# A change to a kernel

A Trainium2 kernel in Tile. Each change is traced through the code before it is run; then its result is given, and at the end why.

## The inputs

From the reference program:

~~~python
kernel_name = 'mk_conv_attn_hybrid_d2_conv_nchw256_7828d5'
~~~

The reference program's inputs, by name, type and shape:

~~~text
x: float32 [8, 256, 32, 32]
L0_conv_w_qkv: float32 [256, 1536]
L0_conv_b_qkv: float32 [1536]
L0_conv_w_out: float32 [512, 256]
L0_conv_b_out: float32 [256]
L1_attn_W: float32 [256, 256]
L1_ffn_router_w: float32 [8, 256]
L1_ffn_w1: float32 [8, 256, 256]
L1_ffn_b1: float32 [8, 256]
L1_ffn_w2: float32 [8, 256, 256]
L1_ffn_b2: float32 [8, 256]
~~~

## The kernel

This version passes the check below.

~~~python
from contextlib import ExitStack
import concourse.bass as bass
import concourse.tile as tile
from concourse import mybir
from concourse.bass import ts
from concourse.masks import make_identity
from concourse._compat import with_exitstack
from concourse.ap import dram_disjoint_views
F32 = mybir.dt.float32
I32 = mybir.dt.int32
AF = mybir.ActivationFunctionType
ALU = mybir.AluOpType
AX = mybir.AxisListType
@with_exitstack
def kernel_body(
    ctx: ExitStack,
    tc: tile.TileContext,
    x: bass.AP,
    w_qkv: bass.AP,
    b_qkv: bass.AP,
    w_out: bass.AP,
    b_out: bass.AP,
    W: bass.AP,
    router_w: bass.AP,
    w1: bass.AP,
    b1: bass.AP,
    w2: bass.AP,
    b2: bass.AP,
    out: bass.AP,
):
    nc = tc.nc
    P = 128
    B, C, S = x.shape
    E, D, FF = w1.shape
    INNER = w_out.shape[0]
    DK = 64
    SCALE = DK ** (-0.5)
    NCC = C // P
    NT = S // P
    NH2 = S // 512
    NPAIR = INNER // P
    NFC = FF // P
    GROUPS = [[0, 1, 2, 3], [4, 5, 6], [7]]
    WROW = NCC * FF + NFC * D + NFC + D
    NWB = 3
    dram = ctx.enter_context(tc.tile_pool(name="dram", bufs=1, space=bass.MemoryType.DRAM))
    const = ctx.enter_context(tc.tile_pool(name="const", bufs=1))
    one = ctx.enter_context(tc.tile_pool(name="one", bufs=1))
    two = ctx.enter_context(tc.tile_pool(name="two", bufs=2))
    four = ctx.enter_context(tc.tile_pool(name="four", bufs=4))
    small = ctx.enter_context(tc.tile_pool(name="small", bufs=6))
    rowp = ctx.enter_context(tc.tile_pool(name="rowp", bufs=6))
    keep = ctx.enter_context(tc.tile_pool(name="keep", bufs=6))
    ps_big = ctx.enter_context(tc.tile_pool(name="ps_big", bufs=3, space=bass.MemoryType.PSUM))
    ps_acc = ctx.enter_context(tc.tile_pool(name="ps_acc", bufs=2, space=bass.MemoryType.PSUM))
    def big(name):
        return ps_big.tile([P, 1024], F32, tag="big", name=name)
    def acc(name):
        return ps_acc.tile([P, 512], F32, tag="acc", name=name)
    def load_x(b):
        xT = two.tile([P, NCC, S], F32, tag="xT", name=f"xT_{b}")
        nc.sync.dma_start(xT, x[b].rearrange("(cc p) s -> p cc s", p=P))
        return xT
    wqkv = const.tile([P, NCC, 3, INNER], F32, name="wqkv")
    w_src = w_qkv.rearrange("(cc p) (h t d) -> p cc t h d", p=P, t=3, d=DK)
    for t in range(3):
        for cc in range(NCC):
            nc.sync.dma_start(
                wqkv[:, cc, t, :].rearrange("p (h d) -> p h d", d=DK), w_src[:, cc, t]
            )
    next_x = load_x(0)
    b_src = b_qkv.rearrange("(h t d) -> t h d", t=3, d=DK)
    b_rows = four.tile([NPAIR, 2, P], F32, tag="xb", name="b_rows")
    for t in range(2):
        nc.sync.dma_start(
            b_rows[:, t, :].rearrange("g (h d) -> g h d", d=DK),
            b_src[t].rearrange("(g h) d -> g h d", h=2),
        )
    b_v = const.tile([P, INNER], F32, name="b_v")
    nc.sync.dma_start(
        b_v.rearrange("p (h d) -> p h d", d=DK), b_src[2].partition_broadcast(P)
    )
    wo = const.tile([P, NPAIR, C], F32, name="wo")
    nc.sync.dma_start(wo, w_out.rearrange("(g p) c -> p g c", p=P))
    b_o = const.tile([P, C], F32, name="b_o")
    nc.sync.dma_start(b_o, b_out.partition_broadcast(P))
    W_rows = two.tile([P, NCC, D], F32, tag="tr", name="W_rows")
    nc.gpsimd.dma_start(W_rows, W.rearrange("(ec p) d -> p ec d", p=P))
    r_rows = four.tile([E, D], F32, tag="hb", name="r_rows")
    nc.gpsimd.dma_start(r_rows, router_w)
    b1_rows = four.tile([E * NFC, P], F32, tag="vs", name="b1_rows")
    nc.gpsimd.dma_start(b1_rows, b1.rearrange("e (fc p) -> (e fc) p", p=P))
    ident = const.tile([P, P], F32, name="ident")
    make_identity(nc, ident)
    rank = const.tile([P, NT, E], F32, name="rank")
    for e in range(E):
        nc.gpsimd.memset(rank[:, :, e : e + 1], float(E - e))
    e_iota = const.tile([P, E], F32, name="e_iota")
    nc.gpsimd.iota(
        e_iota, [[1, E]], base=0, channel_multiplier=0, allow_small_or_imprecise_dtypes=True
    )
    NBMAX = max(2 * len(g) * NT + E - 1 for g in GROUPS)
    b_iota = const.tile([P, NBMAX], F32, name="b_iota")
    nc.gpsimd.iota(
        b_iota, [[1, NBMAX]], base=0, channel_multiplier=0, allow_small_or_imprecise_dtypes=True
    )
    p_iota = const.tile([P, 1], F32, name="p_iota")
    nc.gpsimd.iota(
        p_iota, [[1, 1]], base=0, channel_multiplier=1, allow_small_or_imprecise_dtypes=True
    )
    ones = const.tile([P, P], F32, name="ones")
    nc.gpsimd.memset(ones, 1.0)
    before = const.tile([P, P], F32, name="before")
    nc.gpsimd.affine_select(
        before,
        ones,
        pattern=[[1, P]],
        base=0,
        channel_multiplier=-1,
        compare_op=ALU.is_gt,
        fill=0.0,
    )
    later = const.tile([P, E, NT], F32, name="later")
    nc.gpsimd.memset(later, 1.0)
    nc.gpsimd.memset(later[:, :, 0:1], 0.0)
    zero = const.tile([P, 2 * D], F32, name="zero")
    nc.gpsimd.memset(zero, 0.0)
    wpack = dram.tile([E * P, WROW], F32, name="wpack")
    wp = wpack.rearrange("(e p) c -> e p c", p=P)
    for dc in range(NCC):
        nc.gpsimd.dma_start(
            wp[:, :, ts(dc, FF)], w1.rearrange("e (dc p) f -> dc e p f", p=P)[dc]
        )
    for fc in range(NFC):
        at = NCC * FF
        nc.gpsimd.dma_start(
            wp[:, :, at + fc * D : at + (fc + 1) * D],
            w2.rearrange("e (fc p) d -> fc e p d", p=P)[fc],
        )
    at = NCC * FF + NFC * D + NFC
    for e in range(E):
        nc.gpsimd.dma_start(wp[e, :, at : at + D], b2[e].partition_broadcast(P))
    wbs = [const.tile([P, WROW], F32, name=f"wb_{i}") for i in range(NWB)]
    ps = acc("ps_bqk")
    for t in range(2):
        nc.tensor.transpose(ps[:, ts(t, NPAIR)], b_rows[:, t, :], ident[:NPAIR, :NPAIR])
    b_qk = const.tile([P, 2, NPAIR], F32, name="b_qk")
    nc.vector.tensor_copy(b_qk.rearrange("p t g -> p (t g)"), ps[:, : 2 * NPAIR])
    ps = acc("ps_W")
    for ec in range(NCC):
        for dc in range(NCC):
            nc.tensor.transpose(
                ps[:, dc * D + ec * P : dc * D + (ec + 1) * P], W_rows[:, ec, ts(dc, P)], ident
            )
    WT = const.tile([P, NCC, D], F32, name="WT")
    nc.vector.tensor_copy(WT.rearrange("p dc e -> p (dc e)"), ps)
    ps = acc("ps_r")
    for dc in range(NCC):
        nc.tensor.transpose(ps[:, ts(dc, E)], r_rows[:, ts(dc, P)], ident[:E, :E])
    rT = const.tile([P, NCC, E], F32, name="rT")
    nc.vector.tensor_copy(rT.rearrange("p dc e -> p (dc e)"), ps[:, : NCC * E])
    ps = acc("ps_b1")
    nc.tensor.transpose(ps[:, : E * NFC], b1_rows, ident[: E * NFC, : E * NFC])
    b1T = const.tile([P, E * NFC], F32, name="b1T")
    nc.vector.tensor_copy(b1T, ps[:, : E * NFC])
    at = NCC * FF + NFC * D
    nc.sync.dma_start(
        wpack.rearrange("(e p) c -> p e c", p=P)[:, :, at : at + NFC],
        b1T.rearrange("p (e fc) -> p e fc", fc=NFC),
    )
    def bcast(t, n):
        return t.unsqueeze(2).to_broadcast([P, NT, n])
    def layer_norm(t, dst, eps, name):
        mv = small.tile([P, NT, 2], F32, tag="mv", name=f"mv_{name}")
        for i in range(NT):
            st = small.tile([P, nc.vector.BN_STATS_DIM], F32, tag="st", name=f"st_{name}_{i}")
            nc.vector.bn_stats(st, t[:, i, :])
            nc.vector.bn_aggr(mv[:, i, :], st)
        rstd = small.tile([P, NT], F32, tag="rstd", name=f"rstd_{name}")
        nc.vector.tensor_scalar_add(rstd, mv[:, :, 1], eps)
        nc.scalar.activation(rstd, rstd, AF.Sqrt)
        nc.vector.reciprocal(rstd, rstd)
        for i in range(NT):
            nc.vector.tensor_scalar(
                dst[:, i, :], t[:, i, :], mv[:, i, 0:1], rstd[:, i : i + 1], ALU.subtract, ALU.mult
            )
    def to_channels(t, dst, name):
        for cc in range(NCC):
            pt = big(f"pt_{name}_{cc}")
            for i in range(NT):
                nc.tensor.transpose(pt[:, ts(i, P)], t[:, i, ts(cc, P)], ident)
            nc.vector.tensor_copy(dst[:, cc, :], pt)
    def project(b, xT, g, t):
        pq = big(f"pqk_{b}_{g}_{t}")
        for cc in range(NCC):
            for n in range(NH2):
                nc.tensor.matmul(
                    pq[:, ts(n, 512)],
                    wqkv[:, cc, t, ts(g, P)],
                    xT[:, cc, ts(n, 512)],
                    start=(cc == 0),
                    stop=(cc == NCC - 1),
                )
        dst = two.tile([P, S], F32, tag=f"qk{t}", name=f"qk{t}_{b}_{g}")
        nc.vector.tensor_scalar(
            dst, pq, b_qk[:, t, g : g + 1], SCALE if t == 0 else 1.0, ALU.add, ALU.mult
        )
        return dst
    def values(b, xT):
        v = one.tile([P, NT, INNER], F32, tag="v", name=f"v_{b}")
        for i in range(0, NT, 2):
            pv = big(f"pv_{b}_{i}")
            for j in range(2):
                for cc in range(NCC):
                    nc.tensor.matmul(
                        pv[:, ts(j, 512)],
                        xT[:, cc, ts(i + j, P)],
                        wqkv[:, cc, 2, :],
                        start=(cc == 0),
                        stop=(cc == NCC - 1),
                    )
            for j in range(2):
                nc.vector.tensor_add(v[:, i + j, :], pv[:, ts(j, 512)], b_v)
        return v
    def head_scores(b, g, j, q, k, v):
        sums = small.tile([P, 2], F32, tag="sums", name=f"sums_{b}_{g}_{j}")
        exps = []
        pss = []
        for h in range(2):
            pss.append(big(f"psc_{b}_{g}_{j}_{h}"))
        for n in range(NH2):
            for h in range(2):
                r = slice(h * DK, (h + 1) * DK)
                nc.tensor.matmul(
                    pss[h][:, ts(n, 512)], k[r, ts(j, P)], q[r, ts(n, 512)], start=True, stop=True
                )
        for h in range(2):
            nmax = small.tile([P, 1], F32, tag="nmax", name=f"nmax_{b}_{g}_{j}_{h}")
            nc.vector.tensor_reduce(nmax, pss[h], AX.X, ALU.max, negate=True)
            ex = four.tile([P, 1024], F32, tag="exps", name=f"ex_{b}_{g}_{j}_{h}")
            nc.scalar.activation(
                ex, pss[h], AF.Exp, bias=nmax, scale=1.0, accum_out=sums[:, h : h + 1]
            )
            exps.append(ex)
        rs = small.tile([P, 2], F32, tag="rs", name=f"rs_{b}_{g}_{j}")
        nc.vector.reciprocal(rs, sums)
        vs = four.tile([P, 2, DK], F32, tag="vs", name=f"vs_{b}_{g}_{j}")
        nc.vector.tensor_mul(
            vs,
            v[:, j, ts(g, P)].rearrange("p (h d) -> p h d", d=DK),
            rs.unsqueeze(2).to_broadcast([P, 2, DK]),
        )
        return exps, vs
    def head_values(j, exps, vs, po):
        for n in range(NH2):
            for h in range(2):
                nc.tensor.matmul(
                    po[n][h * DK : (h + 1) * DK, :],
                    vs[:, h, :],
                    exps[h][:, ts(n, 512)],
                    start=(j == 0),
                    stop=(j == NT - 1),
                )
    def layer0(b, xT):
        v = values(b, xT)
        res = one.tile([P, NPAIR, S], F32, tag="res", name=f"res_{b}")
        pending = None
        def finish(g, j, exps, vs, po):
            head_values(j, exps, vs, po)
            if j == NT - 1:
                for n in range(NH2):
                    nc.scalar.copy(res[:, g, ts(n, 512)], po[n])
        for g in range(NPAIR):
            q = project(b, xT, g, 0)
            k = project(b, xT, g, 1)
            po = None
            for j in range(NT):
                exps, vs = head_scores(b, g, j, q, k, v)
                if pending is not None:
                    finish(*pending)
                if po is None:
                    po = [acc(f"po_{b}_{g}_{n}") for n in range(NH2)]
                pending = (g, j, exps, vs, po)
        finish(*pending)
        t1 = two.tile([P, NT, C], F32, tag="t1", name=f"t1_{b}")
        for i in range(NT):
            pr = acc(f"pr_{b}_{i}")
            for g in range(NPAIR):
                nc.tensor.matmul(
                    pr[:, :C], res[:, g, ts(i, P)], wo[:, g, :], start=(g == 0), stop=False
                )
            for cc in range(NCC):
                nc.tensor.matmul(
                    pr[:, ts(cc, P)], xT[:, cc, ts(i, P)], ident, start=False, stop=(cc == NCC - 1)
                )
            nc.vector.tensor_add(t1[:, i, :], pr[:, :C], b_o)
        return t1
    def attend(b, t1):
        n1 = one.tile([P, NT, D], F32, tag="n", name=f"n1_{b}")
        layer_norm(t1, n1, 1e-5, f"a{b}")
        nT = one.tile([P, NCC, S], F32, tag="nT", name=f"nT_{b}")
        to_channels(n1, nT, f"n1_{b}")
        xa = one.tile([P, NCC, S], F32, tag="xa", name=f"xa_{b}")
        for ec in range(NCC):
            px = big(f"px_{b}_{ec}")
            for dc in range(NCC):
                for n in range(NH2):
                    nc.tensor.matmul(
                        px[:, ts(n, 512)],
                        WT[:, dc, ts(ec, P)],
                        nT[:, dc, ts(n, 512)],
                        start=(dc == 0),
                        stop=(dc == NCC - 1),
                    )
            nc.vector.tensor_copy(xa[:, ec, :], px)
        t2 = t1
        def scores(i):
            psc = big(f"ps1_{b}_{i}")
            for ec in range(NCC):
                for n in range(NH2):
                    nc.tensor.matmul(
                        psc[:, ts(n, 512)],
                        xa[:, ec, ts(i, P)],
                        nT[:, ec, ts(n, 512)],
                        start=(ec == 0),
                        stop=(ec == NCC - 1),
                    )
            nmax = small.tile([P, 1], F32, tag="nmax", name=f"nmax1_{b}_{i}")
            nc.vector.tensor_reduce(nmax, psc, AX.X, ALU.max, negate=True)
            ex = four.tile([P, 1024], F32, tag="exps", name=f"ex1_{b}_{i}")
            ssum = small.tile([P, 1], F32, tag="ssum", name=f"ssum_{b}_{i}")
            nc.scalar.activation(ex, psc, AF.Exp, bias=nmax, scale=1.0, accum_out=ssum)
            return ex, ssum
        def mix(i, ex, ssum):
            pt = big(f"pa_{b}_{i}")
            for m in range(NT):
                nc.tensor.transpose(pt[:, ts(m, P)], ex[:, ts(m, P)], ident)
            aT = two.tile([P, S], F32, tag="tr", name=f"aT_{b}_{i}")
            nc.vector.tensor_copy(aT, pt)
            py = acc(f"py_{b}_{i}")
            for m in range(NT):
                nc.tensor.matmul(
                    py[:, :D], aT[:, ts(m, P)], n1[:, m, :], start=(m == 0), stop=(m == NT - 1)
                )
            rs = small.tile([P, 1], F32, tag="rs1", name=f"rs1_{b}_{i}")
            nc.vector.reciprocal(rs, ssum)
            nc.vector.scalar_tensor_tensor(
                t2[:, i, :], py[:, :D], rs, t1[:, i, :], ALU.mult, ALU.add
            )
        pending = None
        for i in range(NT):
            now = (i, *scores(i))
            if pending is not None:
                mix(*pending)
            pending = now
        mix(*pending)
        return t2
    def gates(b, nT):
        pl = acc(f"pl_{b}")
        for i in range(NT):
            for dc in range(NCC):
                nc.tensor.matmul(
                    pl[:, ts(i, E)],
                    nT[:, dc, ts(i, P)],
                    rT[:, dc, :],
                    start=(dc == 0),
                    stop=(dc == NCC - 1),
                )
        def tmp(tag):
            return small.tile([P, NT, E], F32, tag=tag, name=f"{tag}_{b}", bufs=1)
        def col(tag):
            return small.tile([P, NT], F32, tag=tag, name=f"{tag}_{b}", bufs=1)
        pl3 = pl[:, : NT * E].rearrange("p (i e) -> p i e", e=E)
        m = col("g_m")
        nc.vector.tensor_reduce(m, pl3, AX.X, ALU.max)
        p = tmp("g_p")
        nc.vector.tensor_sub(p, pl3, bcast(m, E))
        nc.scalar.activation(p, p, AF.Exp)
        z = col("g_z")
        nc.vector.tensor_reduce(z, p, AX.X, ALU.add)
        nc.vector.reciprocal(z, z)
        nc.vector.tensor_mul(p, p, bcast(z, E))
        def first_of_max(src, tag):
            top, best = col(f"{tag}_top"), col(f"{tag}_best")
            hot = tmp(f"{tag}_hot")
            nc.vector.tensor_reduce(top, src, AX.X, ALU.max)
            nc.vector.tensor_tensor(hot, src, bcast(top, E), ALU.is_equal)
            nc.vector.tensor_mul(hot, hot, rank)
            nc.vector.tensor_reduce(best, hot, AX.X, ALU.max)
            nc.vector.tensor_tensor(hot, hot, bcast(best, E), ALU.is_equal)
            return top, hot
        top1, hot1 = first_of_max(p, "g_1")
        rest = tmp("g_rest")
        nc.vector.scalar_tensor_tensor(rest, hot1, -2.0, p, ALU.mult, ALU.add)
        top2, hot2 = first_of_max(rest, "g_2")
        total = col("g_total")
        nc.vector.tensor_add(total, top1, top2)
        nc.vector.tensor_scalar_max(total, total, 1e-12)
        nc.vector.reciprocal(total, total)
        gate = keep.tile([P, 2, NT], F32, tag="gate", name=f"gate_{b}")
        nc.vector.tensor_mul(gate[:, 0], top1, total)
        nc.vector.tensor_mul(gate[:, 1], top2, total)
        return gate, (hot1, hot2)
    class Group:
        def __init__(self, n, items):
            self.n, self.items = n, items
            self.cap = len(items) * S
            self.nb = 2 * len(items) * NT + E - 1
            self.rows = dram.tile([E * self.cap, D], F32, name=f"rows_{n}")
            self.views = dram_disjoint_views(self.rows, 2 * NT * len(items))
            self.y = dram.tile([self.nb * P, D], F32, name=f"y_{n}")
            self.sums = [dram.tile([P, NT, D], F32, name=f"sums_{b}") for b in items]
            self.counts = None
            self.kept = {}
            per = E * self.cap // (2 * P)
            for c in range(0, per, 32):
                nc.sync.dma_start(
                    self.rows.rearrange("(p c r) d -> p c (r d)", p=P, r=2)[:, c : c + 32],
                    zero.unsqueeze(1).to_broadcast([P, 32, 2 * D]),
                )
    def dispatch(b, t2, group):
        n2 = one.tile([P, NT, D], F32, tag="n", name=f"n2_{b}")
        layer_norm(t2, n2, 1e-5, f"f{b}")
        nT = one.tile([P, NCC, S], F32, tag="nT", name=f"n2T_{b}")
        to_channels(n2, nT, f"n2_{b}")
        gate, hots = gates(b, nT)
        def tmp(tag):
            return small.tile([P, NT, E], F32, tag=tag, name=f"{tag}_{b}", bufs=1)
        both = tmp("d_both")
        nc.vector.tensor_add(both, hots[0], hots[1])
        pc = acc(f"pc_{b}")
        flat = both.rearrange("p i e -> p (i e)")
        nc.tensor.matmul(pc[:, : NT * E], before, flat, start=True, stop=True)
        pn = acc(f"pn_{b}")
        nc.tensor.matmul(pn[:, : NT * E], ones, flat, start=True, stop=True)
        per = small.tile([P, E, NT], F32, tag="d_per", name=f"d_per_{b}", bufs=1)
        nc.vector.tensor_copy(per, pn[:, : NT * E].rearrange("p (i e) -> p e i", e=E))
        upto = small.tile([P, E, NT], F32, tag="d_upto", name=f"d_upto_{b}", bufs=1)
        nc.vector.tensor_tensor_scan(
            upto.rearrange("p e i -> p (e i)"),
            later.rearrange("p e i -> p (e i)"),
            per.rearrange("p e i -> p (e i)"),
            0.0,
            ALU.mult,
            ALU.add,
        )
        rows = tmp("d_rows")
        nc.vector.tensor_sub(rows.rearrange("p i e -> p e i"), upto, per)
        nc.vector.tensor_add(
            rows, rows, pc[:, : NT * E].rearrange("p (i e) -> p i e", e=E)
        )
        counts = keep.tile([P, E], F32, tag="counts", name=f"counts_{b}")
        if group.counts is None:
            nc.vector.tensor_copy(counts, upto[:, :, NT - 1])
        else:
            nc.vector.tensor_add(
                rows, rows, group.counts.unsqueeze(1).to_broadcast([P, NT, E])
            )
            nc.vector.tensor_add(counts, group.counts, upto[:, :, NT - 1])
        group.counts = counts
        kept = []
        for k in range(2):
            hot = hots[k]
            sel = tmp("d_sel")
            nc.vector.tensor_mul(sel, hot, rows)
            row = keep.tile([P, NT], F32, tag=f"row{k}", name=f"row{k}_{b}")
            nc.vector.tensor_reduce(row, sel, AX.X, ALU.add)
            nc.vector.tensor_mul(sel, hot, e_iota.unsqueeze(1).to_broadcast([P, NT, E]))
            exp = keep.tile([P, NT], F32, tag=f"exp{k}", name=f"exp{k}_{b}")
            nc.vector.tensor_reduce(exp, sel, AX.X, ALU.add)
            to = small.tile([P, NT], F32, tag="d_to", name=f"d_to_{b}_{k}", bufs=2)
            nc.vector.scalar_tensor_tensor(to, exp, float(group.cap), row, ALU.mult, ALU.add)
            at = small.tile([P, NT], I32, tag="d_at", name=f"d_at_{b}_{k}", bufs=2)
            nc.vector.tensor_copy(at, to)
            kept.append((row, exp, at))
        for i in range(NT):
            for k in range(2):
                at = kept[k][2]
                view = group.views[2 * (NT * group.items.index(b) + i) + k]
                nc.gpsimd.indirect_dma_start(
                    out=view[:, :],
                    out_offset=bass.IndirectOffsetOnAxis(ap=at[:, i : i + 1], axis=0),
                    in_=n2[:, i, :],
                    in_offset=None,
                )
        nc.gpsimd.tensor_add(t2, t2, n2)
        nc.sync.dma_start(group.sums[group.items.index(b)], t2)
        group.kept[b] = gate, [(row, exp) for row, exp, _ in kept]
    def plan(group):
        n, nb, cap = group.n, group.nb, group.cap
        counts = group.counts
        steps = cap // P
        def tmp(tag, shape, dtype=F32):
            return small.tile([P, *shape], dtype, tag=tag, name=f"{tag}_{n}", bufs=1)
        below = tmp("p_below", [E, steps])
        edge = tmp("p_edge", [steps])
        nc.vector.tensor_scalar_mul(edge, b_iota[:, :steps], float(P))
        nc.vector.tensor_tensor(
            below,
            counts.unsqueeze(2).to_broadcast([P, E, steps]),
            edge.unsqueeze(1).to_broadcast([P, E, steps]),
            ALU.is_gt,
        )
        blocks = tmp("p_blocks", [E])
        nc.vector.tensor_reduce(blocks, below, AX.X, ALU.add)
        ends = tmp("p_ends", [E])
        nc.vector.tensor_tensor_scan(ends, ones[:, :E], blocks, 0.0, ALU.mult, ALU.add)
        first = keep.tile([P, E], F32, tag="first", name=f"first_{n}", bufs=2)
        nc.vector.tensor_sub(first, ends, blocks)
        mine = tmp("p_mine", [nb, E])
        of = b_iota[:, :nb].unsqueeze(2).to_broadcast([P, nb, E])
        nc.vector.tensor_tensor(
            mine, of, ends.unsqueeze(1).to_broadcast([P, nb, E]), ALU.is_ge
        )
        e_of = tmp("p_e", [nb])
        nc.vector.tensor_reduce(e_of, mine, AX.X, ALU.add)
        nc.vector.tensor_scalar_min(e_of, e_of, float(E - 1))
        nc.vector.tensor_tensor(
            mine,
            e_of.unsqueeze(2).to_broadcast([P, nb, E]),
            e_iota.unsqueeze(1).to_broadcast([P, nb, E]),
            ALU.is_equal,
        )
        base = tmp("p_base", [E])
        nc.vector.tensor_scalar(base, first, -float(P), p_iota, ALU.mult, ALU.add)
        last = tmp("p_last", [E])
        nc.vector.tensor_scalar(last, counts, 1.0, -1.0, ALU.max, ALU.add)
        work = tmp("p_work", [nb, E])
        lo, hi = tmp("p_lo", [nb]), tmp("p_hi", [nb])
        for dst, src in ((lo, base), (hi, last)):
            nc.vector.tensor_mul(work, mine, src.unsqueeze(1).to_broadcast([P, nb, E]))
            nc.vector.tensor_reduce(dst, work, AX.X, ALU.add)
        nc.vector.scalar_tensor_tensor(lo, b_iota[:, :nb], float(P), lo, ALU.mult, ALU.add)
        nc.vector.tensor_tensor(lo, lo, hi, ALU.min)
        nc.vector.scalar_tensor_tensor(lo, e_of, float(cap), lo, ALU.mult, ALU.add)
        row_at = keep.tile([P, NBMAX], I32, tag="row_at", name=f"row_at_{n}", bufs=2)
        nc.vector.tensor_copy(row_at[:, :nb], lo)
        nc.vector.tensor_scalar(hi, e_of, float(P), p_iota, ALU.mult, ALU.add)
        same = tmp("p_same", [nb])
        nc.vector.tensor_tensor(
            same[:, NWB:], e_of[:, NWB:], e_of[:, : nb - NWB], ALU.is_equal
        )
        nc.vector.scalar_tensor_tensor(
            hi[:, NWB:], same[:, NWB:], float(E * P), hi[:, NWB:], ALU.mult, ALU.add
        )
        w_at = keep.tile([P, NBMAX], I32, tag="w_at", name=f"w_at_{n}", bufs=2)
        nc.vector.tensor_copy(w_at[:, :nb], hi)
        for b in group.items:
            gate, kept = group.kept[b]
            ats = []
            for k, (row, exp) in enumerate(kept):
                hot = small.tile([P, NT, E], F32, tag="d_sel", name=f"p_hot_{b}_{k}", bufs=1)
                nc.vector.tensor_tensor(
                    hot,
                    exp.unsqueeze(2).to_broadcast([P, NT, E]),
                    e_iota.unsqueeze(1).to_broadcast([P, NT, E]),
                    ALU.is_equal,
                )
                nc.vector.tensor_mul(
                    hot, hot, first.unsqueeze(1).to_broadcast([P, NT, E])
                )
                to = small.tile([P, NT], F32, tag="d_to", name=f"p_to_{b}_{k}", bufs=2)
                nc.vector.tensor_reduce(to, hot, AX.X, ALU.add)
                nc.vector.scalar_tensor_tensor(to, to, float(P), row, ALU.mult, ALU.add)
                at = keep.tile([P, NT], I32, tag=f"yat{k}", name=f"yat{k}_{b}")
                nc.vector.tensor_copy(at, to)
                ats.append(at)
            group.kept[b] = gate, ats
        return row_at, w_at
    def experts(group):
        n = group.n
        row_at, w_at = plan(group)
        def fetch(b):
            wb = wbs[b % NWB]
            nc.gpsimd.indirect_dma_start(
                out=wb[:, :],
                out_offset=None,
                in_=wpack[:, :],
                in_offset=bass.IndirectOffsetOnAxis(ap=w_at[:, b : b + 1], axis=0),
                bounds_check=E * P - 1,
                oob_is_err=False,
            )
            xr = rowp.tile([P, D], F32, tag="xr", name=f"xr_{n}_{b}")
            nc.gpsimd.indirect_dma_start(
                out=xr[:, :],
                out_offset=None,
                in_=group.rows[:, :],
                in_offset=bass.IndirectOffsetOnAxis(ap=row_at[:, b : b + 1], axis=0),
            )
            px = big(f"px_{n}_{b}")
            for dc in range(NCC):
                nc.tensor.transpose(px[:, ts(dc, P)], xr[:, ts(dc, P)], ident)
            xb = four.tile([P, NCC, P], F32, tag="xb", name=f"xb_{n}_{b}")
            nc.vector.tensor_copy(xb.rearrange("p c t -> p (c t)"), px[:, : NCC * P])
            return xb
        def hidden(b, xb):
            wb = wbs[b % NWB]
            ph = big(f"ph_{n}_{b}")
            for fc in range(NFC):
                for dc in range(NCC):
                    nc.tensor.matmul(
                        ph[:, ts(fc, P)],
                        wb[:, dc * FF + fc * P : dc * FF + (fc + 1) * P],
                        xb[:, dc, :],
                        start=(dc == 0),
                        stop=(dc == NCC - 1),
                    )
            hT = four.tile([P, NFC, P], F32, tag="hb", name=f"hb_{n}_{b}")
            at = NCC * FF + NFC * D
            for fc in range(NFC):
                nc.scalar.activation(
                    hT[:, fc, :],
                    ph[:, ts(fc, P)],
                    AF.Gelu,
                    bias=wb[:, at + fc : at + fc + 1],
                    scale=1.0,
                )
            return hT
        def collect(b, hT):
            wb = wbs[b % NWB]
            py = acc(f"pe_{n}_{b}")
            at = NCC * FF
            for fc in range(NFC):
                nc.tensor.matmul(
                    py[:, :D],
                    hT[:, fc, :],
                    wb[:, at + fc * D : at + (fc + 1) * D],
                    start=(fc == 0),
                    stop=(fc == NFC - 1),
                )
            at += NFC * D + NFC
            yb = four.tile([P, D], F32, tag="yb", name=f"yb_{n}_{b}")
            nc.vector.tensor_add(yb, py[:, :D], wb[:, at : at + D])
            nc.sync.dma_start(group.y[ts(b, P), :], yb)
        line = [None, None]
        for b in range(group.nb + 2):
            if line[1] is not None:
                collect(*line[1])
            line[1] = (line[0][0], hidden(*line[0])) if line[0] is not None else None
            line[0] = (b, fetch(b)) if b < group.nb else None
    def results(group):
        for b in group.items:
            gate, ats = group.kept[b]
            sums = group.sums[group.items.index(b)]
            total = one.tile([P, NT, D], F32, tag="n", name=f"o_{b}")
            nc.sync.dma_start(total, sums)
            for i in range(NT):
                for k in range(2):
                    yk = four.tile([P, D], F32, tag="yk", name=f"yk{k}_{b}_{i}")
                    nc.gpsimd.indirect_dma_start(
                        out=yk[:, :],
                        out_offset=None,
                        in_=group.y[:, :],
                        in_offset=bass.IndirectOffsetOnAxis(ap=ats[k][:, i : i + 1], axis=0),
                    )
                    nc.vector.scalar_tensor_tensor(
                        total[:, i, :],
                        yk,
                        gate[:, k, i : i + 1],
                        total[:, i, :],
                        ALU.mult,
                        ALU.add,
                    )
            for cc in range(NCC):
                pt = big(f"pout_{b}_{cc}")
                for i in range(NT):
                    nc.tensor.transpose(pt[:, ts(i, P)], total[:, i, ts(cc, P)], ident)
                oT = two.tile([P, S], F32, tag="tr", name=f"oT_{b}_{cc}")
                nc.vector.tensor_copy(oT, pt)
                nc.sync.dma_start(out[b, ts(cc, P), :], oT)
    groups = [Group(n, items) for n, items in enumerate(GROUPS)]
    waiting = []
    for b in range(B):
        group = next(g for g in groups if b in g.items)
        xT = next_x
        if b + 1 < B:
            next_x = load_x(b + 1)
        t1 = layer0(b, xT)
        t2 = attend(b, t1)
        dispatch(b, t2, group)
        for g in waiting:
            experts(g)
            results(g)
        waiting = [group] if b == group.items[-1] else []
    for g in waiting:
        experts(g)
        results(g)
_INS = [
    "x",
    "L0_conv_w_qkv",
    "L0_conv_b_qkv",
    "L0_conv_w_out",
    "L0_conv_b_out",
    "L1_attn_W",
    "L1_ffn_router_w",
    "L1_ffn_w1",
    "L1_ffn_b1",
    "L1_ffn_w2",
    "L1_ffn_b2",
]
def kernel(**inputs):
    import numpy as _np
    import concourse.bacc as _bacc
    from concourse.bass_utils import run_bass_kernel_spmd as _run
    nc = _bacc.Bacc("TRN2", target_bir_lowering=False, num_devices=1)
    shape = inputs["x"].shape
    flat = (shape[0], shape[1], shape[2] * shape[3])
    arrays, args = {}, []
    for name in _INS:
        a = _np.ascontiguousarray(inputs[name])
        if name == "x":
            a = a.reshape(flat)
        arrays[f"in_{name}_dram"] = a
        args.append(
            nc.dram_tensor(
                f"in_{name}_dram", a.shape, mybir.dt.from_np(a.dtype), kind="ExternalInput"
            ).ap()
        )
    args.append(nc.dram_tensor("out_0_dram", flat, F32, kind="ExternalOutput").ap())
    with tile.TileContext(nc) as tc:
        kernel_body(tc, *args)
    r = _run(nc, [arrays], core_ids=[0])
    return r.results[0]["out_0_dram"].reshape(shape)
~~~

## The check

Each version is built for the chip and then run in the instruction-level simulator with its race detector on. The run must end, and the outputs must be finite and agree with the reference within bounds. A version can fail by a data race, a semaphore race, a deadlock, NaN or inf, wrong values, a read of memory that it has not written, or a refusal by the build. The simulator fills memory that was never written with NaN and refuses most reads of bytes that still belong to an earlier tile. Tile gives a tile its slot at its first write; tiles of one tag take their slots in the order in which the code first writes them, while other ready work may be reordered; a deadlock over slots is found when the kernel is built.

## Change 1, to the kernel above

~~~diff
--- before.py
+++ after.py
@@ -40,7 +40,9 @@
     NH2 = S // 512
     NPAIR = INNER // P
     NFC = FF // P
-    GROUPS = [[0, 1, 2, 3], [4, 5, 6], [7]]
+    GROUPS = [list(range(B - 1)), [B - 1]]
+    R = 2
+    BR = R * P
     WROW = NCC * FF + NFC * D + NFC + D
     NWB = 3
     dram = ctx.enter_context(tc.tile_pool(name="dram", bufs=1, space=bass.MemoryType.DRAM))
@@ -49,8 +51,8 @@
     two = ctx.enter_context(tc.tile_pool(name="two", bufs=2))
     four = ctx.enter_context(tc.tile_pool(name="four", bufs=4))
     small = ctx.enter_context(tc.tile_pool(name="small", bufs=6))
-    rowp = ctx.enter_context(tc.tile_pool(name="rowp", bufs=6))
-    keep = ctx.enter_context(tc.tile_pool(name="keep", bufs=6))
+    rowp = ctx.enter_context(tc.tile_pool(name="rowp", bufs=3))
+    keep = ctx.enter_context(tc.tile_pool(name="keep", bufs=8))
     ps_big = ctx.enter_context(tc.tile_pool(name="ps_big", bufs=3, space=bass.MemoryType.PSUM))
     ps_acc = ctx.enter_context(tc.tile_pool(name="ps_acc", bufs=2, space=bass.MemoryType.PSUM))
     def big(name):
@@ -70,7 +72,7 @@
             )
     next_x = load_x(0)
     b_src = b_qkv.rearrange("(h t d) -> t h d", t=3, d=DK)
-    b_rows = four.tile([NPAIR, 2, P], F32, tag="xb", name="b_rows")
+    b_rows = two.tile([NPAIR, 2, P], F32, tag="xb", name="b_rows")
     for t in range(2):
         nc.sync.dma_start(
             b_rows[:, t, :].rearrange("g (h d) -> g h d", d=DK),
@@ -86,7 +88,7 @@
     nc.sync.dma_start(b_o, b_out.partition_broadcast(P))
     W_rows = two.tile([P, NCC, D], F32, tag="tr", name="W_rows")
     nc.gpsimd.dma_start(W_rows, W.rearrange("(ec p) d -> p ec d", p=P))
-    r_rows = four.tile([E, D], F32, tag="hb", name="r_rows")
+    r_rows = two.tile([E, D], F32, tag="hb", name="r_rows")
     nc.gpsimd.dma_start(r_rows, router_w)
     b1_rows = four.tile([E * NFC, P], F32, tag="vs", name="b1_rows")
     nc.gpsimd.dma_start(b1_rows, b1.rearrange("e (fc p) -> (e fc) p", p=P))
@@ -99,7 +101,7 @@
     nc.gpsimd.iota(
         e_iota, [[1, E]], base=0, channel_multiplier=0, allow_small_or_imprecise_dtypes=True
     )
-    NBMAX = max(2 * len(g) * NT + E - 1 for g in GROUPS)
+    NBMAX = max(2 * len(g) * S // BR + E - 1 for g in GROUPS)
     b_iota = const.tile([P, NBMAX], F32, name="b_iota")
     nc.gpsimd.iota(
         b_iota, [[1, NBMAX]], base=0, channel_multiplier=0, allow_small_or_imprecise_dtypes=True
@@ -107,6 +109,10 @@
     p_iota = const.tile([P, 1], F32, name="p_iota")
     nc.gpsimd.iota(
         p_iota, [[1, 1]], base=0, channel_multiplier=1, allow_small_or_imprecise_dtypes=True
+    )
+    r_iota = const.tile([P, 1], F32, name="r_iota")
+    nc.gpsimd.iota(
+        r_iota, [[1, 1]], base=0, channel_multiplier=R, allow_small_or_imprecise_dtypes=True
     )
     ones = const.tile([P, P], F32, name="ones")
     nc.gpsimd.memset(ones, 1.0)
@@ -123,7 +129,7 @@
     later = const.tile([P, E, NT], F32, name="later")
     nc.gpsimd.memset(later, 1.0)
     nc.gpsimd.memset(later[:, :, 0:1], 0.0)
-    zero = const.tile([P, 2 * D], F32, name="zero")
+    zero = one.tile([P, 2 * D], F32, tag="n", name="zero")
     nc.gpsimd.memset(zero, 0.0)
     wpack = dram.tile([E * P, WROW], F32, name="wpack")
     wp = wpack.rearrange("(e p) c -> e p c", p=P)
@@ -261,7 +267,7 @@
                     start=(j == 0),
                     stop=(j == NT - 1),
                 )
-    def layer0(b, xT):
+    def layer0(b, xT, between):
         v = values(b, xT)
         res = one.tile([P, NPAIR, S], F32, tag="res", name=f"res_{b}")
         pending = None
@@ -281,8 +287,10 @@
                 if po is None:
                     po = [acc(f"po_{b}_{g}_{n}") for n in range(NH2)]
                 pending = (g, j, exps, vs, po)
+            for group, item in between[g]:
+                results(group, [item])
         finish(*pending)
-        t1 = two.tile([P, NT, C], F32, tag="t1", name=f"t1_{b}")
+        t1 = one.tile([P, NT, C], F32, tag="t1", name=f"t1_{b}")
         for i in range(NT):
             pr = acc(f"pr_{b}_{i}")
             for g in range(NPAIR):
@@ -405,10 +413,10 @@
         def __init__(self, n, items):
             self.n, self.items = n, items
             self.cap = len(items) * S
-            self.nb = 2 * len(items) * NT + E - 1
+            self.nb = 2 * self.cap // BR + E - 1
             self.rows = dram.tile([E * self.cap, D], F32, name=f"rows_{n}")
             self.views = dram_disjoint_views(self.rows, 2 * NT * len(items))
-            self.y = dram.tile([self.nb * P, D], F32, name=f"y_{n}")
+            self.y = dram.tile([self.nb * BR, D], F32, name=f"y_{n}")
             self.sums = [dram.tile([P, NT, D], F32, name=f"sums_{b}") for b in items]
             self.counts = None
             self.kept = {}
@@ -489,12 +497,12 @@
     def plan(group):
         n, nb, cap = group.n, group.nb, group.cap
         counts = group.counts
-        steps = cap // P
+        steps = cap // BR
         def tmp(tag, shape, dtype=F32):
             return small.tile([P, *shape], dtype, tag=tag, name=f"{tag}_{n}", bufs=1)
         below = tmp("p_below", [E, steps])
         edge = tmp("p_edge", [steps])
-        nc.vector.tensor_scalar_mul(edge, b_iota[:, :steps], float(P))
+        nc.vector.tensor_scalar_mul(edge, b_iota[:, :steps], float(BR))
         nc.vector.tensor_tensor(
             below,
             counts.unsqueeze(2).to_broadcast([P, E, steps]),
@@ -522,16 +530,13 @@
             ALU.is_equal,
         )
         base = tmp("p_base", [E])
-        nc.vector.tensor_scalar(base, first, -float(P), p_iota, ALU.mult, ALU.add)
-        last = tmp("p_last", [E])
-        nc.vector.tensor_scalar(last, counts, 1.0, -1.0, ALU.max, ALU.add)
+        nc.vector.tensor_scalar(base, first, -float(BR), r_iota, ALU.mult, ALU.add)
         work = tmp("p_work", [nb, E])
         lo, hi = tmp("p_lo", [nb]), tmp("p_hi", [nb])
-        for dst, src in ((lo, base), (hi, last)):
-            nc.vector.tensor_mul(work, mine, src.unsqueeze(1).to_broadcast([P, nb, E]))
-            nc.vector.tensor_reduce(dst, work, AX.X, ALU.add)
-        nc.vector.scalar_tensor_tensor(lo, b_iota[:, :nb], float(P), lo, ALU.mult, ALU.add)
-        nc.vector.tensor_tensor(lo, lo, hi, ALU.min)
+        nc.vector.tensor_mul(work, mine, base.unsqueeze(1).to_broadcast([P, nb, E]))
+        nc.vector.tensor_reduce(lo, work, AX.X, ALU.add)
+        nc.vector.scalar_tensor_tensor(lo, b_iota[:, :nb], float(BR), lo, ALU.mult, ALU.add)
+        nc.vector.tensor_scalar_min(lo, lo, float(cap - R))
         nc.vector.scalar_tensor_tensor(lo, e_of, float(cap), lo, ALU.mult, ALU.add)
         row_at = keep.tile([P, NBMAX], I32, tag="row_at", name=f"row_at_{n}", bufs=2)
         nc.vector.tensor_copy(row_at[:, :nb], lo)
@@ -561,7 +566,7 @@
                 )
                 to = small.tile([P, NT], F32, tag="d_to", name=f"p_to_{b}_{k}", bufs=2)
                 nc.vector.tensor_reduce(to, hot, AX.X, ALU.add)
-                nc.vector.scalar_tensor_tensor(to, to, float(P), row, ALU.mult, ALU.add)
+                nc.vector.scalar_tensor_tensor(to, to, float(BR), row, ALU.mult, ALU.add)
                 at = keep.tile([P, NT], I32, tag=f"yat{k}", name=f"yat{k}_{b}")
                 nc.vector.tensor_copy(at, to)
                 ats.append(at)
@@ -580,18 +585,19 @@
                 bounds_check=E * P - 1,
                 oob_is_err=False,
             )
-            xr = rowp.tile([P, D], F32, tag="xr", name=f"xr_{n}_{b}")
+            xr = rowp.tile([P, R, D], F32, tag="xr", name=f"xr_{n}_{b}")
             nc.gpsimd.indirect_dma_start(
-                out=xr[:, :],
+                out=xr.rearrange("p r d -> p (r d)"),
                 out_offset=None,
                 in_=group.rows[:, :],
                 in_offset=bass.IndirectOffsetOnAxis(ap=row_at[:, b : b + 1], axis=0),
             )
             px = big(f"px_{n}_{b}")
             for dc in range(NCC):
-                nc.tensor.transpose(px[:, ts(dc, P)], xr[:, ts(dc, P)], ident)
-            xb = four.tile([P, NCC, P], F32, tag="xb", name=f"xb_{n}_{b}")
-            nc.vector.tensor_copy(xb.rearrange("p c t -> p (c t)"), px[:, : NCC * P])
+                for r in range(R):
+                    nc.tensor.transpose(px[:, ts(dc * R + r, P)], xr[:, r, ts(dc, P)], ident)
+            xb = two.tile([P, NCC, BR], F32, tag="xb", name=f"xb_{n}_{b}")
+            nc.vector.tensor_copy(xb.rearrange("p c t -> p (c t)"), px[:, : NCC * BR])
             return xb
         def hidden(b, xb):
             wb = wbs[b % NWB]
@@ -599,18 +605,18 @@
             for fc in range(NFC):
                 for dc in range(NCC):
                     nc.tensor.matmul(
-                        ph[:, ts(fc, P)],
+                        ph[:, ts(fc, BR)],
                         wb[:, dc * FF + fc * P : dc * FF + (fc + 1) * P],
                         xb[:, dc, :],
                         start=(dc == 0),
                         stop=(dc == NCC - 1),
                     )
-            hT = four.tile([P, NFC, P], F32, tag="hb", name=f"hb_{n}_{b}")
+            hT = two.tile([P, NFC, BR], F32, tag="hb", name=f"hb_{n}_{b}")
             at = NCC * FF + NFC * D
             for fc in range(NFC):
                 nc.scalar.activation(
                     hT[:, fc, :],
-                    ph[:, ts(fc, P)],
+                    ph[:, ts(fc, BR)],
                     AF.Gelu,
                     bias=wb[:, at + fc : at + fc + 1],
                     scale=1.0,
@@ -620,26 +626,31 @@
             wb = wbs[b % NWB]
             py = acc(f"pe_{n}_{b}")
             at = NCC * FF
-            for fc in range(NFC):
-                nc.tensor.matmul(
-                    py[:, :D],
-                    hT[:, fc, :],
-                    wb[:, at + fc * D : at + (fc + 1) * D],
-                    start=(fc == 0),
-                    stop=(fc == NFC - 1),
-                )
+            for r in range(R):
+                for fc in range(NFC):
+                    nc.tensor.matmul(
+                        py[:, ts(r, D)],
+                        hT[:, fc, ts(r, P)],
+                        wb[:, at + fc * D : at + (fc + 1) * D],
+                        start=(fc == 0),
+                        stop=(fc == NFC - 1),
+                    )
             at += NFC * D + NFC
-            yb = four.tile([P, D], F32, tag="yb", name=f"yb_{n}_{b}")
-            nc.vector.tensor_add(yb, py[:, :D], wb[:, at : at + D])
-            nc.sync.dma_start(group.y[ts(b, P), :], yb)
+            yb = two.tile([P, R, D], F32, tag="yb", name=f"yb_{n}_{b}")
+            nc.vector.tensor_add(
+                yb,
+                py.rearrange("p (r d) -> p r d", d=D),
+                wb[:, at : at + D].unsqueeze(1).to_broadcast([P, R, D]),
+            )
+            nc.sync.dma_start(group.y[ts(b, BR), :].rearrange("(p r) d -> p r d", r=R), yb)
         line = [None, None]
         for b in range(group.nb + 2):
             if line[1] is not None:
                 collect(*line[1])
             line[1] = (line[0][0], hidden(*line[0])) if line[0] is not None else None
             line[0] = (b, fetch(b)) if b < group.nb else None
-    def results(group):
-        for b in group.items:
+    def results(group, items):
+        for b in items:
             gate, ats = group.kept[b]
             sums = group.sums[group.items.index(b)]
             total = one.tile([P, NT, D], F32, tag="n", name=f"o_{b}")
@@ -666,7 +677,7 @@
                 for i in range(NT):
                     nc.tensor.transpose(pt[:, ts(i, P)], total[:, i, ts(cc, P)], ident)
                 oT = two.tile([P, S], F32, tag="tr", name=f"oT_{b}_{cc}")
-                nc.vector.tensor_copy(oT, pt)
+                nc.scalar.copy(oT, pt)
                 nc.sync.dma_start(out[b, ts(cc, P), :], oT)
     groups = [Group(n, items) for n, items in enumerate(GROUPS)]
     waiting = []
@@ -675,16 +686,18 @@
         xT = next_x
         if b + 1 < B:
             next_x = load_x(b + 1)
-        t1 = layer0(b, xT)
+        between = [[] for _ in range(NPAIR)]
+        for g in waiting:
+            experts(g)
+            for at, item in enumerate(g.items):
+                between[at * NPAIR // len(g.items)].append((g, item))
+        t1 = layer0(b, xT, between)
         t2 = attend(b, t1)
         dispatch(b, t2, group)
-        for g in waiting:
-            experts(g)
-            results(g)
         waiting = [group] if b == group.items[-1] else []
     for g in waiting:
         experts(g)
-        results(g)
+        results(g, g.items)
 _INS = [
     "x",
     "L0_conv_w_qkv",
~~~

### Trace

1. Hunks in order.
 - GROUPS becomes [[0..6],[7]]; R=2, BR=256 appear.
 - rowp bufs 6→3, keep bufs 6→8.
 - b_rows and r_rows move to pool `two`, tags "xb" and "hb".
 - NBMAX uses BR; new const `r_iota` with multiplier 2.
 - `zero` moves to `one`, tag "n".
 - layer0 takes `between` and calls `results` after each head pair; t1 moves from `two` to `one`.
 - Group: nb and y use BR.
 - plan: steps, edge, base, lo and `to` use BR; `last` is removed and the clamp is `cap - R`.
 - fetch: xr [P,2,D], four transposes, xb [P,NCC,256] in `two`.
 - hidden: 256-column slices; hT in `two`.
 - collect: r loop filling 512 columns; yb [P,2,D] in `two`; y stored as "(p r) d".
 - results takes items; oT is copied by ScalarE.
 - Main loop: experts before layer0, results spread through it.

2. Sizes. The code implies B=8, S=1024 (`big` holds S columns and NH2 pairs of 512), NT=8, C=D=256 (ps_W fills 512), INNER=512, NPAIR=4, NCC=2. In the passing code group [7] zeroes with per = E*1024/256 = 4E in chunks of exactly 32, so E is a multiple of 8; take E=8. FF: `ts(fc, BR)` in a 1024-column tile needs NFC≤4. Could FF be 1024? Passing-code bytes with FF=512: const about 53.8k, `one` 57,344, `two` 57,344, `four` 38,912, rowp 6,144: about 213.5k before small and keep. FF=1024 would add about 24.6k for wbs and 8k for hb, about 246k, above the physical 229,376 bytes that the Trainium skill's SBUF page gives. So NFC≤4 and ph ends at column 1024 or earlier.

3. Space change. xb: 4×1024 to 2×2048, equal. hb equal. yb equal. xr: 6×1024 to 3×2048, equal. t1 frees 8192 and zero frees 2048. keep gains two slots on eight small tags (gate 64 B, the others 32 B), under 2 KiB even if each is padded to 128 B. NBMAX goes from 64+7=71 to 56+7=63, steps from 32 to 28, so the p_ tiles shrink. The total falls. PSUM stays 3×2+2=8 banks.

4. Zeroing. Group 0: cap=7168, per=8*7168/256=224=7×32, so every slice is a full 32. Group 1: per=32. All E*cap rows are covered. Is `zero` overwritten too early in its single "n" slot? Its memset is the first write of the tag; the next tile of the tag is n1_0, whose first write waits for the zeroing DMAs to finish reading. All Groups are built before the loop, so no later zeroing reads it. Closed.

5. Block planning. edge = s*256 for s<28; counting counts>edge gives ceil(count/256), at most 28 since count≤7168. The sum of ceilings is at most 14336/256+7=63=nb. Group 1: 8+7=15, and `same[:, NWB:]` has 12 columns. No overrun.

6. Row addresses. base = -256*first+2p; lo = 256*(b-first)+2p, clamped to cap-2, plus e*cap. First trip b=0 on expert 0: lo=2p, rows 0..255. A middle block, second of its expert: 256+2p. Does the clamp disturb a real row? Real local rows are <7168 and lo is even, so any pair holding one has lo≤7166. Trailing blocks beyond ends use e=7 and first[7]≤b, so lo is non-negative and the clamp stops at 7166. The greatest start is 57342 and two rows end at 57343, the last row. All values are exact in fp32. Closed by `tensor_scalar_min(lo, lo, float(cap - R))`.

7. Removal of `last`: the gather now reads rows past the count. Who wrote them? The zeroing of step 4 covers them, so the values are finite 0; their y rows are never addressed by a token. Is the scatter ordered after zeroing and the gather after both? They are accesses of rows and its views, which Tile tracks; no new alias is added. The view count is 112 for 57344 rows, the index reaches 2*(8*6+7)+1=111, in range.

8. The gather itself: out [P,512], in_ rows 256 wide, index per partition. The start is row_at*256 elements, and 512 contiguous elements are two adjacent rows if the transfer length follows `out`. Whether the builder accepts an out row longer than the source row is not printed; the Trainium skill does not say. Offset and extent agree with the intended contents, so this stays a residual risk.

9. Token order. The transpose of xr[:, r, dc] lands at px columns dc*256+r*128+p; xb[:, dc, t] has t=r*128+p. hidden keeps t. collect reads `hT[:, fc, ts(r, P)]`, so py[p, r*256+d] is token (p,r), local row 2p+r. The store "(p r) d" puts it at y[b*256+2p+r]. The lookup is first*256+row = (first+row//256)*256+row%256. Same row. The bias broadcast [P,2,D] matches py and yb.

10. PSUM flags. ph holds two fc regions per 2 KiB bank; py holds two r regions. The PSUM page says start clears the whole bank's bits on the quadrants it writes, but not data. Each region's accumulation ends before the next starts (dc inside fc; fc inside r), and no finished region receives a later accumulating matmul. Output widths 256 stay within a bank. Closed.

11. Pipeline slots. Trip b runs collect(b-2), hidden(b-1), fetch(b). xb_b is written after hidden(b-1) has consumed xb_{b-1}; hT_{b-1} after collect(b-2). Two slots suffice, also for yb. wb[b%3] was last read by collect(b-3), one trip earlier. Last trips 63 and 64 drain with no fetch. The first three blocks of each group always load their weights, since `same` touches only NWB onward.

12. keep lifetimes. At b=7, gate_0..6 and yat_0..6 await results until inside layer0(7), and gate_7 comes later: eight tiles, eight slots. row and exp of seven items live until plan(0), also ≤8. Six would not hold seven; bufs=8 does. row_at, w_at and first have two slots, two groups.

13. results inside layer0(7). at*4//7 gives 0,0,1,1,2,2,3: every item once, inside NPAIR=4. With po holding both acc slots, does results ask for acc? It uses big, "n", yk and "tr" only. The pending exps (two of four slots) are untouched; pending pss were already read by Exp, so big slots free up. Pair g+1 then does project, head_scores and finish before taking new po. No cycle. n2_6 leaves "n" after its scatters and add; n1_7 comes after o_6. Yk waits on y stores, all from experts called before layer0.

14. t1 in one slot: t1_{b+1} is first written after `dma_start(group.sums[...], t2)` of b in code order; none of b's readers wait on t1_{b+1}. It costs overlap only. results is defined later but resolved at call, and `group` in the layer0 loop is local.

15. `nc.scalar.copy(oT, pt)`: ScalarE may read PSUM and write SBUF; pt spans two banks, as Exp over pss does. The r_iota pointer scalar is fp32 [P,1], written at setup before plan.

16. Weighing. No index, slot or bank fault was found. The riskiest access is the two-row gather, bounded by the `cap - R` clamp and covered by the zeroing; the only open point is the builder's acceptance of the wider out row. The forecast is a pass.

Verdict before the run: it passes the check (chance of passing: 82 in 100).

### Result

The version passed the check. It also gave the right result on a Trainium2 chip.

## Why change 1 passed

A near version deadlocked:

~~~text
DeadlockException: Deadlock detected!
Tile o_0_12531 (needed by I-12532, InstDMACopy from kernel.py::657) is waiting for a slot of tag 'n' of pool 'one' (bufs=1); all of that tag's slots are held by n2_6_10071.
Tile gate_6_10178 (needed by I-10179, InstTensorTensor from kernel.py::409) is waiting for a slot of tag 'gate' of pool 'keep' (bufs=6); all of that tag's slots are held by gate_0_1545, gate_1_2983, gate_2_4422, gate_3_5861, gate_4_7300, gate_5_8739.
Tile d_sel_6_10208 (needed by I-10209, InstTensorTensor from kernel.py::473) is waiting for a slot of tag 'd_sel' of pool 'small' (bufs=1); all of that tag's slots are held by d_sel_6_10197.
[cut]
~~~

From that version to this one:

~~~diff
--- before.py
+++ after.py
@@ -53,5 +53,5 @@
     small = ctx.enter_context(tc.tile_pool(name="small", bufs=6))
     rowp = ctx.enter_context(tc.tile_pool(name="rowp", bufs=3))
-    keep = ctx.enter_context(tc.tile_pool(name="keep", bufs=6))
+    keep = ctx.enter_context(tc.tile_pool(name="keep", bufs=8))
     ps_big = ctx.enter_context(tc.tile_pool(name="ps_big", bufs=3, space=bass.MemoryType.PSUM))
     ps_acc = ctx.enter_context(tc.tile_pool(name="ps_acc", bufs=2, space=bass.MemoryType.PSUM))
~~~

The likeliest break was the number of items whose tiles live at once in pool `keep`. The rule is in the code and the message: `gate_b` is last read in `results`, and `row`/`exp` in `plan`, neither of which runs before the whole group is dispatched. With `GROUPS = [list(range(B - 1)), [B - 1]]` that means seven items at once.

The only differing line, `bufs=8` against `bufs=6`, prevents the deadlock. With six, `gate_6` finds every slot held by `gate_0` to `gate_5`. `gate_0` is released only after `results` uses it with `o_0`. `o_0` wants the single slot of tag "n", held by `n2_6`, whose scatters sit in `dispatch` of item 6 behind the stuck tiles.

The third line, on `d_sel_6_10208`, likely shows the same shortage in `row0` or `exp0`: the first `d_sel` cannot be released until those reductions have a slot. The message does not name them.

With eight slots, seven items fit, and results inside `layer0(b, xT, between)` drain the gates. The older groups held at most five gates (four items plus the next dispatched), so six sufficed there.

The changed row pairing also holds: gather at 2p, store as "(p r) d", lookup at first*256+row. The simulator and chip runs agree.

The trace in hindsight. The forecast was right. Step 12 decided it: "Six would not hold seven; bufs=8 does", which is exactly the near version's deadlock; step 13 closed the path through tag "n".

Step 3 is false in one figure: "under 2 KiB even if each is padded to 128 B"; eight tags times two slots times 128 B is 2048 B, exactly 2 KiB. The total still falls, since t1 and `zero` free 10,240 B.

Steps 2 and 3 inferred B, E and FF, though the inputs print them. Step 7 leaned on the builder's tracking of the disjoint views, and step 8 left open whether a 512-element out row over 256-element source rows is accepted. The passing run settles both for this kernel, and the chip's right result supports the two-row gather there.

To carry over. When a change enlarges a group whose tiles are read only after its last member is dispatched, count the members alive at once against the pool's `bufs`, and check whether releasing the oldest needs a single-slot tag held by the newest.
